# Pipelined grouped convolution and sign-matrix product: input-reload ordering, residual gating and placement of the weight conversion in the prologue

A Trainium2 kernel in raw Bass, reviewed for correctness before it was run.

## The reference

~~~python
import numpy as np
import jax
import jax.numpy as jnp
def _softmax(x, axis=-1):
    return jax.nn.softmax(x, axis=axis)
def _gelu(x):
    return jax.nn.gelu(x, approximate=True)
def _silu(x):
    return jax.nn.silu(x)
def _sigmoid(x):
    return jax.nn.sigmoid(x)
def _layernorm(x, axis=-1, eps=1e-05):
    m = jnp.mean(x, axis=axis, keepdims=True)
    v = jnp.var(x, axis=axis, keepdims=True)
    return (x - m) / jnp.sqrt(v + eps)
def _scatter_add(tgt, idx, src, axis=0):
    return tgt.at[idx].add(src)
def _segment_sum(src, seg, n):
    return jax.ops.segment_sum(src, seg, n)
kernel_name = 'mk_adaln_ffn_d1_seqx_r4_aed725'
def setup_inputs(seed: int=0):
    np.random.seed(seed)
    _w = jnp.asarray
    def _rec_inputs():
        import jax
        import jax.numpy as jnp
        _rk = jax.random.key(seed)
        x = -0.000125 + 0.9999 * jax.random.normal(jax.random.fold_in(_rk, 1), (32, 64, 1024), jnp.float32)
        _lenS = 64 - jax.random.randint(jax.random.fold_in(_rk, 7), (32,), 0, max(1, 64 // 4) + 1, jnp.int32)
        _lenS2 = 64 - jax.random.randint(jax.random.fold_in(_rk, 8), (32,), 0, max(1, 64 // 4) + 1, jnp.int32)
        cond_128 = 0.0061147 + 1.02565 * jax.random.normal(jax.random.fold_in(_rk, 11), (32, 128), jnp.float32)
        fside_S_0 = -0.022604 + 0.987366 * jax.random.normal(jax.random.fold_in(_rk, 12), (64,), jnp.float32)
        return (x, cond_128, fside_S_0)
    x, cond_128, fside_S_0 = _rec_inputs()
    def _L0_cond_setup():
        import jax, jax.numpy as jnp
        import numpy as np
        from jax import lax
        N, C_IN, L = (32, 64, 1024)
        C_OUT, K, GROUPS = (64, 9, 4)
        C_DIM, PAD, STRIDE = (128, 4, 1)
        key = jax.random.key(seed)
        k1, k2, k3, k4, k5 = jax.random.split(key, 5)
        x = jax.random.normal(k1, (N, C_IN, L), dtype=jnp.float32)
        c = jax.random.normal(k2, (N, C_DIM), dtype=jnp.float32)
        weight = jax.random.normal(k3, (C_OUT, C_IN // GROUPS, K), dtype=jnp.float32)
        c_weight = jax.random.normal(k4, (C_OUT, C_DIM), dtype=jnp.float32)
        bias = jax.random.normal(k5, (C_OUT,), dtype=jnp.float32)
        return {'x': x, 'c': c, 'weight': weight, 'c_weight': c_weight, 'bias': bias}
    _L0_cond_all = _L0_cond_setup()
    _L0_cond_in = {k: v for k, v in _L0_cond_all.items() if k in ('weight', 'c_weight')}
    del _L0_cond_all
    def _L0_ffn_setup():
        import jax, jax.numpy as jnp
        import numpy as np
        import math
        IN_DIM = 1024
        FEATURES = 1024
        BATCH, SEQ = (8, 512)
        key = jax.random.key(seed)
        kx, kk = jax.random.split(key)
        x = jax.random.normal(kx, (BATCH, SEQ, IN_DIM), dtype=jnp.float32)
        kernel = jax.random.randint(kk, (IN_DIM, FEATURES), 0, 2) > 0
        scale = jnp.asarray(1.0 / math.sqrt(IN_DIM), dtype=jnp.float32)
        return {'x': x, 'kernel': kernel, 'scale': scale}
    _L0_ffn_all = _L0_ffn_setup()
    _L0_ffn_in = {k: v for k, v in _L0_ffn_all.items() if k in ('kernel', 'scale')}
    del _L0_ffn_all
    return {'x': x, 'cond_128': cond_128, 'fside_S_0': fside_S_0, 'L0_cond_weight': _L0_cond_in['weight'], 'L0_cond_c_weight': _L0_cond_in['c_weight'], 'L0_ffn_kernel': _L0_ffn_in['kernel'], 'L0_ffn_scale': _L0_ffn_in['scale']}
def reference(x, cond_128, fside_S_0, L0_cond_weight, L0_cond_c_weight, L0_ffn_kernel, L0_ffn_scale):
    import jax
    import jax.numpy as jnp
    def _L0_cond_ref(x, c, weight, c_weight, bias):
        import jax, jax.numpy as jnp
        import numpy as np
        from jax import lax
        N, C_IN, L = (32, 64, 1024)
        C_OUT, K, GROUPS = (64, 9, 4)
        C_DIM, PAD, STRIDE = (128, 4, 1)
        out = lax.conv_general_dilated(x, weight, window_strides=(STRIDE,), padding=[(PAD, PAD)], dimension_numbers=('NCH', 'OIH', 'NCH'), feature_group_count=GROUPS)
        ctx = jnp.einsum('nd,od->no', c, c_weight)
        out = out + ctx[:, :, None] + bias[None, :, None]
        return out
    def _L0_ffn_ref(x, kernel, scale):
        import jax, jax.numpy as jnp
        import numpy as np
        import math
        IN_DIM = 1024
        FEATURES = 1024
        BATCH, SEQ = (8, 512)
        w = kernel.astype(x.dtype) * 2.0 - 1.0
        return scale * jnp.einsum('bsi,if->bsf', x, w)
    x = x + _L0_ffn_ref(_L0_cond_ref(x, cond_128, L0_cond_weight, L0_cond_c_weight, fside_S_0), L0_ffn_kernel, L0_ffn_scale)
    return x
_drawn_inputs = setup_inputs
def setup_inputs(seed=0):
    import zlib
    import numpy as np
    out = dict(_drawn_inputs(seed))
    spreads = {}
    factors = {}
    for name, (base, spread) in spreads.items():
        noise = np.random.default_rng([zlib.crc32(name.encode()), seed]).standard_normal(out[name].shape)
        drawn = base * np.exp(spread * noise) if base else spread * noise
        out[name] = jnp.asarray(drawn.astype(out[name].dtype))
    for name, factor in factors.items():
        out[name] = (out[name] * factor).astype(out[name].dtype)
    return out
~~~

## The kernel before

This version deadlocked:

~~~text
DeadlockException: Deadlock detected!
simulate(): machine quiescent with 14 timeline(s) still parked — deadlock:
  core 0 I-1088: parked on SemWait { wait: SyncWait { sync_type: semaphore, id: 96, ant_name: Some("barrier_Pool_Activation_PE_DVE_SP_gather"), wait_mode: sem_ge_imm, wait_value: Some(4), wait_reg: None }, receive_overhead_ns: 8 }
  core 0 I-178: parked on SemWait { wait: SyncWait { sync_type: semaphore, id: 124, ant_name: Some("t1_done"), wait_mode: sem_ge_imm, wait_value: Some(3), wait_reg: None }, receive_overhead_ns: 8 }
  core 0 I-180: parked on DeviceAcquire { device: Engine { engine: Activation, component: WAIT_STAGE }, role: OTHER, parts: DeviceParts { mask: 65535, mode: 0 } }
  core 0 I-182: parked on DeviceAcquire { device: Engine { engine: Activation, component: WAIT_STAGE }, role: OTHER, parts: DeviceParts { mask: 65535, mode: 0 } }
  core 0 I-184: parked on DeviceAcquire { device: Engine { engine: Activation, component: WAIT_STAGE }, role: OTHER, parts: DeviceParts { mask: 65535, mode: 0 } }
  core 0 I-186: parked on DeviceAcquire { device: Engine { engine: Activation, component: WAIT_STAGE }, role: OTHER, parts: DeviceParts { mask: 65535, mode: 0 } }
  core 0 I-188: parked on DeviceAcquire { device: Engine { engine: Activation, component: WAIT_STAGE }, role: OTHER, parts: DeviceParts { mask: 65535, mode: 0 } }
[cut]
~~~

~~~python
import concourse.bass as bass
from concourse import mybir
from contextlib import ExitStack
F32 = mybir.dt.float32
F32R = mybir.dt.float32r
ALU = mybir.AluOpType
ACT = mybir.ActivationFunctionType
P = 128
N, C, L = 32, 64, 1024
TAPS, PAD, GROUPS = 9, 4, 4
CG = C // GROUPS
B = P // CG
M = L // B
PAIRS = N * C // P
NG = 2 * GROUPS
HALF = NG // 2
D = 128
BANK = 512
FH = L // BANK
KP = TAPS + 2 * (B - 1)
def conv_product_kernel(nc, x, cond, bias, weight, c_weight, w_bool, scale, out):
    x_pairs = x.rearrange("(j a) c l -> j (a c) l", a=2)
    out_pairs = out.rearrange("(j a) c l -> j (a c) l", a=2)
    ctx = ExitStack()
    with ctx:
        def sb(name, shape, dt=F32):
            return ctx.enter_context(nc.sbuf_tensor(name, shape, dt))
        def ps(name, shape):
            return ctx.enter_context(nc.psum_tensor(name, shape, F32))
        def sem(name):
            return ctx.enter_context(nc.semaphore(name))
        ident = sb("ident", [P, P])
        ones = sb("ones", [P, P], F32R)
        w_bytes = sb("w_bytes", [P, B, L], mybir.dt.uint8)
        w_sign = sb("w_sign", [P, B, L], F32R)
        w_colsum = sb("w_colsum", [P, L])
        taps_nat = sb("taps_nat", [C, CG, TAPS])
        taps_pad = sb("taps_pad", [C, KP, CG])
        toeplitz = sb("toeplitz", [P, 2, GROUPS, B, CG])
        cond_nat = sb("cond_nat", [N, D])
        cw_nat = sb("cw_nat", [C, D])
        cond_t = sb("cond_t", [D, N])
        cw_t = sb("cw_t", [D, 2, C])
        bias_col = sb("bias_col", [P, 1])
        scale_col = sb("scale_col", [P, 1])
        shift = sb("shift", [P, PAIRS])
        tail_nat = sb("tail_nat", [P, CG, PAD])
        tail_blk = sb("tail_blk", [P, B, CG])
        tail_t = sb("tail_t", [P, N * GROUPS])
        x_nat = [sb(f"x_nat{s}", [P, PAD + L]) for s in range(2)]
        x_blk = [sb(f"x_blk{s}", [P, NG, B, CG]) for s in range(2)]
        x_tr = [sb(f"x_tr{s}", [P, NG, M + 1]) for s in range(2)]
        y_hi = [sb(f"y_hi{s}", [P, B, NG, CG], F32R) for s in range(2)]
        y_lo = [sb(f"y_lo{s}", [P, B, NG, CG], F32R) for s in range(2)]
        result = sb("result", [P, PAIRS, L])
        ps_t1 = ps("ps_t1", [P, B, P])
        ps_t2 = ps("ps_t2", [P, NG, M])
        ps_conv = ps("ps_conv", [P, NG, B, CG])
        ps_out = ps("ps_out", [P, FH, BANK])
        ps_toep = ps_conv[:, :, :, :].rearrange("r a b c -> r (a b c)").rearrange(
            "r (s p g o) -> r s p g o", s=2, p=B, g=GROUPS)
        ps_cond = ps_out[:, 0, 0:N]
        ps_cw = ps_out[:, 0, N:N + C]
        ps_tail = ps_out[:, 0, P:P + N * GROUPS]
        ps_ctx = ps_out[:, 1, 0:N]
        taps_in, w_in, small_in, col_in, tail_in = map(
            sem, ("taps_in", "w_in", "small_in", "col_in", "tail_in"))
        x_in = [sem(f"x_in{s}") for s in range(2)]
        ident_zero, ident_ok, taps_zero, taps_ok, ones_ok, pads_ok, tail_ok = map(
            sem, ("ident_zero", "ident_ok", "taps_zero", "taps_ok", "ones_ok", "pads_ok", "tail_ok"))
        toep_done, toep_ok, small_done, small_ok, ctx_done, shift_ok = map(
            sem, ("toep_done", "toep_ok", "small_done", "small_ok", "ctx_done", "shift_ok"))
        w_ok_act, w_ok_dve, colsum_done, colsum_ok = map(
            sem, ("w_ok_act", "w_ok_dve", "colsum_done", "colsum_ok"))
        t1_done, t2_done, conv_done, out_done = map(sem, ("t1_done", "t2_done", "conv_done", "out_done"))
        blk_ok, tr_ok, edge_ok, hi_ok, lo_ok = map(sem, ("blk_ok", "tr_ok", "edge_ok", "hi_ok", "lo_ok"))
        residual_ok, result_ok, stored = map(sem, ("residual_ok", "result_ok", "stored"))
        block = ctx.enter_context(nc.Block())
        FIRST, LAST = 1, PAIRS - 4
        def steps(eng, step):
            for i in range(-3, FIRST):
                step(i, i % 2)
            with eng.Fori(0, (LAST + 1 - FIRST) // 2) as t:
                for u in range(2):
                    step(2 * t + (FIRST + u), (FIRST + u) % 2)
            for i in range(LAST + 1, PAIRS):
                step(i, i % 2)
        def runs(j):
            return not isinstance(j, int) or 0 <= j < PAIRS
        def at(i, n):
            return isinstance(i, int) and i == n
        def reused(j):
            return not isinstance(j, int) or j >= 2
        def x_count(j, slot):
            return 16 * (j // 2 + 1) if isinstance(j, int) else 8 * (j - slot) + 16
        def row(ap, j):
            return ap[j] if isinstance(j, int) else ap[bass.ds(j, 1)].rearrange("a p l -> (a p) l")
        def line(tile, j, lo=0, hi=L):
            if isinstance(j, int):
                return tile[:, j, lo:hi]
            return tile[:, bass.ds(j, 1), lo:hi].rearrange("p a l -> p (a l)")
        @block.sync
        def _(sp):
            sp.dma_start(taps_nat[:, :, :], weight).then_inc(taps_in, 16)
            def load(j, slot):
                src = row(x_pairs, j)
                if reused(j):
                    read_t1, read_residual = 2 * j - 2, j - 1
                    if not isinstance(j, int):
                        read_t1, read_residual = sp.snap(read_t1), sp.snap(read_residual)
                    sp.wait_ge(t1_done, read_t1)
                    sp.wait_ge(residual_ok, read_residual)
                sp.dma_start(x_nat[slot][:, PAD:PAD + L], src).then_inc(x_in[slot], 16)
            def step(i, par):
                if runs(i + 3):
                    load(i + 3, 1 - par)
                if at(i, -3):
                    sp.dma_start(w_bytes[:, :, :], w_bool.rearrange("(m p) f -> m p f", p=B)).then_inc(w_in, 16)
                if at(i, PAIRS - 1):
                    for f in range(FH):
                        half = slice(f * BANK, (f + 1) * BANK)
                        sp.wait_ge(result_ok, FH * i + f + 1)
                        sp.dma_start(out_pairs[i][:, half], result[:, i, half]).then_inc(stored, 16)
                elif runs(i):
                    sp.wait_ge(result_ok, FH * i + FH)
                    sp.dma_start(row(out_pairs, i), line(result, i)).then_inc(stored, 16)
            steps(sp, step)
            sp.wait_ge(stored, 16 * (PAIRS + 1))
        @block.gpsimd
        def _(pool):
            nc.gpsimd.memset(ident[:, :], 0.0).then_inc(ident_zero, 1)
            pool.wait_ge(ident_zero, 1)
            nc.gpsimd.affine_select(out=ident[:, :], in_=ident[:, :], compare_op=ALU.not_equal, fill=1.0,
                                    base=0, pattern=[[-1, P]], channel_multiplier=1).then_inc(ident_ok, 1)
            nc.gpsimd.memset(ones[:, :].bitcast(F32), 1.0).then_inc(ones_ok, 1)
            pool.dma_start(tail_nat[:, :, :],
                           x.rearrange("n (g c) l -> (n g) c l", g=GROUPS)[:, :, L - PAD:L]).then_inc(tail_in, 16)
            nc.gpsimd.memset(tail_blk[:, PAD:B, :], 0.0).then_inc(tail_ok, 1)
            pool.wait_ge(tail_in, 16)
            nc.gpsimd.tensor_copy(tail_blk[:, 0:PAD, :].rearrange("r q c -> r c q"),
                                  tail_nat[:, :, :]).then_inc(tail_ok, 1)
        @block.scalar
        def _(act):
            act.dma_start(cond_nat[:, :], cond).then_inc(small_in, 16)
            act.dma_start(cw_nat[:, :], c_weight).then_inc(small_in, 16)
            act.dma_start(bias_col[0:C, :], bias).then_inc(col_in, 16)
            act.dma_start(bias_col[C:P, :], bias).then_inc(col_in, 16)
            act.dma_start(scale_col[:, :], scale.to_broadcast([P, 1])).then_inc(col_in, 16)
            for s in range(2):
                act.wait_ge(toep_done, s + 1)
                nc.scalar.copy(toeplitz[:, s].rearrange("r g p o -> r p g o"), ps_toep[:, s]).then_inc(toep_ok, 1)
            def blocks_out(j, slot):
                for h in range(2):
                    act.wait_ge(t1_done, 2 * j + h + 1)
                    if reused(j) and h == 0:
                        act.wait_ge(t2_done, 2 * j - 2)
                    q = slice(h * B // 2, (h + 1) * B // 2)
                    nc.scalar.copy(x_blk[slot][:, :, q, :].rearrange("m a q c -> m q a c"),
                                   ps_t1[:, q, :].rearrange("m q (a c) -> m q a c", c=CG)).then_inc(blk_ok, 1)
            def transposed_out(j, slot):
                for h in range(2):
                    act.wait_ge(t2_done, 2 * j + h + 1)
                    if reused(j) and h == 0:
                        act.wait_ge(conv_done, 2 * j - 2)
                    a = slice(h * HALF, (h + 1) * HALF)
                    nc.scalar.copy(x_tr[slot][:, a, 0:M], ps_t2[:, a, :]).then_inc(tr_ok, 1)
            def high_part(j, slot):
                for h in range(2):
                    act.wait_ge(conv_done, 2 * j + h + 1)
                    if reused(j) and h == 0:
                        act.wait_ge(out_done, FH * (j - 1))
                    a = slice(h * HALF, (h + 1) * HALF)
                    nc.scalar.copy(y_hi[slot][:, :, a, :].rearrange("m p a o -> m a p o"),
                                   ps_conv[:, a, :, :]).then_inc(hi_ok, 1)
            def step(i, par):
                if runs(i + 2):
                    blocks_out(i + 2, par)
                if at(i, -1):
                    act.wait_ge(w_in, 16)
                    nc.scalar.activation(w_sign[:, B // 2:B, :], w_bytes[:, B // 2:B, :], ACT.Copy,
                                         bias=-1.0, scale=2.0).then_inc(w_ok_act, 1)
                if runs(i + 1):
                    high_part(i + 1, 1 - par)
                if runs(i + 2):
                    transposed_out(i + 2, par)
            steps(act, step)
        @block.vector
        def _(dve):
            nc.vector.memset(taps_pad[:, :, :], 0.0).then_inc(taps_zero, 1)
            dve.wait_ge(taps_zero, 1)
            dve.wait_ge(taps_in, 16)
            nc.vector.tensor_copy(taps_pad[:, B - 1:B - 1 + TAPS, :].rearrange("o k c -> o c k"),
                                  taps_nat[:, :, :]).then_inc(taps_ok, 1)
            for s in range(2):
                nc.vector.memset(x_nat[s][:, 0:PAD], 0.0).then_inc(pads_ok, 1)
            dve.wait_ge(small_done, 1)
            nc.vector.tensor_copy(cond_t[:, :], ps_cond)
            for s in range(2):
                nc.vector.tensor_copy(cw_t[:, s, :], ps_cw)
            nc.vector.tensor_copy(tail_t[:, :], ps_tail).then_inc(small_ok, 1)
            dve.wait_ge(w_in, 16)
            for q in range(B // 2):
                last = nc.vector.tensor_scalar(w_sign[:, q, :], w_bytes[:, q, :], 2.0, -1.0, ALU.mult, ALU.add)
            last.then_inc(w_ok_dve, 1)
            dve.wait_ge(ctx_done, 1)
            dve.wait_ge(col_in, 48)
            for s in range(2):
                h = slice(s * C, (s + 1) * C)
                nc.vector.tensor_scalar(shift[h, :], ps_ctx[h].rearrange("r (j a) -> r a j", a=2)[:, s, :],
                                        bias_col[h, :], None, ALU.add).then_inc(shift_ok, 1)
            def edge(j, slot):
                if reused(j):
                    dve.wait_ge(conv_done, 2 * j - 2)
                a = slice(j * NG, (j + 1) * NG) if isinstance(j, int) else bass.ds(j * NG, NG)
                nc.vector.tensor_copy(x_tr[slot][:, :, M], tail_t[:, a]).then_inc(edge_ok, 1)
            def low_part(j, slot):
                for h in range(2):
                    dve.wait_ge(hi_ok, 2 * j + h + 1)
                    a = slice(h * HALF, (h + 1) * HALF)
                    nc.vector.tensor_tensor(y_lo[slot][:, :, a, :].rearrange("m p a o -> m a p o"),
                                            ps_conv[:, a, :, :],
                                            y_hi[slot][:, :, a, :].bitcast(F32).rearrange("m p a o -> m a p o"),
                                            ALU.subtract).then_inc(lo_ok, 1)
            def finish(i, f):
                dve.wait_ge(out_done, FH * i + f + 1)
                dve.wait_ge(residual_ok, i + 1)
                half = line(result, i, f * BANK, (f + 1) * BANK)
                nc.vector.scalar_tensor_tensor(half, ps_out[:, f, :], scale_col[:, :], half,
                                               ALU.mult, ALU.add).then_inc(result_ok, 1)
            def residual(j, slot):
                dve.wait_ge(x_in[slot], x_count(j, slot))
                nc.vector.scalar_tensor_tensor(line(result, j), w_colsum[:, :], shift_of(j),
                                               x_nat[slot][:, PAD:PAD + L],
                                               ALU.mult, ALU.add).then_inc(residual_ok, 1)
            def shift_of(j):
                return shift[:, j:j + 1] if isinstance(j, int) else shift[:, bass.ds(j, 1)]
            def colsum_out():
                for f in range(FH):
                    dve.wait_ge(colsum_done, f + 1)
                    last = nc.vector.tensor_scalar(w_colsum[:, f * BANK:(f + 1) * BANK], ps_out[:, f, :],
                                                   scale_col[:, :], None, ALU.mult)
                    last.then_inc(colsum_ok, 1)
                dve.wait_ge(colsum_ok, FH)
                dve.wait_ge(shift_ok, 2)
            def step(i, par):
                if at(i, -3):
                    colsum_out()
                if at(i, -3) or at(i, -2):
                    edge(i + 3, 1 - par)
                if runs(i):
                    finish(i, 0)
                if runs(i + 1):
                    low_part(i + 1, 1 - par)
                if runs(i):
                    finish(i, 1)
                if runs(i + 3):
                    residual(i + 3, 1 - par)
                    if not (at(i, -3) or at(i, -2)):
                        edge(i + 3, 1 - par)
            steps(dve, step)
        @block.tensor
        def _(pe):
            pe.wait_ge(ident_ok, 1)
            pe.wait_ge(taps_ok, 1)
            for s in range(2):
                for p in range(B):
                    k = (B - 1) - p + B * s
                    last = nc.tensor.transpose(ps_toep[:, s, p].rearrange("r g o -> r (g o)"),
                                               taps_pad[:, k:k + B, :].rearrange("o k c -> o (k c)"),
                                               ident[0:C, 0:C])
                last.then_inc(toep_done, 1)
            def transpose_1(j, slot):
                pe.wait_ge(x_in[slot], x_count(j, slot))
                blocks = x_nat[slot][:, 0:B * M].rearrange("r (m q) -> r q m", q=B)
                for h in range(2):
                    if not at(j, 0):
                        pe.wait_ge(blk_ok, 2 * j - 1 + h)
                    for q in range(h * B // 2, (h + 1) * B // 2):
                        last = nc.tensor.transpose(ps_t1[:, q, :], blocks[:, q, :], ident[:, :])
                    last.then_inc(t1_done, 1)
            def transpose_2(j, slot):
                for h in range(2):
                    if h == 0:
                        pe.wait_ge(blk_ok, 2 * j + 2)
                    if not at(j, 0):
                        pe.wait_ge(tr_ok, 2 * j - 1 + h)
                    for a in range(h * HALF, (h + 1) * HALF):
                        last = nc.tensor.transpose(ps_t2[:, a, :],
                                                   x_blk[slot][:, a].rearrange("m q c -> m (q c)"), ident[:, :])
                    last.then_inc(t2_done, 1)
            def conv(j, slot):
                for h in range(2):
                    pe.wait_ge(tr_ok, 2 * j + h + 1)
                    if h == 0:
                        pe.wait_ge(edge_ok, j + 1)
                    if not at(j, 0):
                        pe.wait_ge(lo_ok, 2 * j - 1 + h)
                    for g in range(GROUPS):
                        a = h * GROUPS + g
                        for s in range(2):
                            last = nc.tensor.matmul(ps_conv[:, a].rearrange("m p o -> m (p o)"),
                                                    x_tr[slot][:, a, s:s + M],
                                                    toeplitz[:, s, g].rearrange("r p o -> r (p o)"),
                                                    start=(s == 0), stop=(s == 1))
                    last.then_inc(conv_done, 1)
            def product(i, slot, f):
                if f == 0:
                    pe.wait_ge(lo_ok, 2 * i + 2)
                if not at(i, 0):
                    pe.wait_ge(result_ok, FH * i - FH + f + 1)
                for p in range(B):
                    for part in (y_hi, y_lo):
                        last = nc.tensor.matmul(ps_out[:, f, :], part[slot][:, p].rearrange("m a o -> m (a o)"),
                                                w_sign[:, p, f * BANK:(f + 1) * BANK],
                                                start=(p == 0 and part is y_hi), stop=(p == B - 1 and part is y_lo))
                last.then_inc(out_done, 1)
            def small_transposes():
                pe.wait_ge(small_in, 32)
                pe.wait_ge(tail_ok, 2)
                nc.tensor.transpose(ps_cond, cond_nat[:, :], ident[0:N, 0:N])
                nc.tensor.transpose(ps_cw, cw_nat[:, :], ident[0:C, 0:C])
                nc.tensor.transpose(ps_tail, tail_blk[:, :, :].rearrange("r q c -> r (q c)"),
                                    ident[:, :]).then_inc(small_done, 1)
            def context():
                pe.wait_ge(small_ok, 1)
                nc.tensor.matmul(ps_ctx, cw_t[:, :, :].rearrange("d s o -> d (s o)"), cond_t[:, :],
                                 start=True, stop=True).then_inc(ctx_done, 1)
            def column_sums():
                pe.wait_ge(ones_ok, 1)
                pe.wait_ge(w_ok_dve, 1)
                pe.wait_ge(w_ok_act, 1)
                pe.wait_ge(shift_ok, 2)
                for f in range(FH):
                    for p in range(B):
                        last = nc.tensor.matmul(ps_out[:, f, :], ones[:, :], w_sign[:, p, f * BANK:(f + 1) * BANK],
                                                start=(p == 0), stop=(p == B - 1))
                    last.then_inc(colsum_done, 1)
            def step(i, par):
                if at(i, -3):
                    pe.wait_ge(pads_ok, 2)
                if at(i, 0):
                    pe.wait_ge(colsum_ok, FH)
                if runs(i):
                    product(i, par, 0)
                if at(i, -1):
                    pe.wait_ge(toep_ok, 2)
                if runs(i + 1):
                    conv(i + 1, 1 - par)
                if runs(i + 2):
                    transpose_2(i + 2, par)
                if at(i, -2):
                    column_sums()
                if runs(i):
                    product(i, par, 1)
                if runs(i + 3):
                    transpose_1(i + 3, 1 - par)
                if at(i, -3):
                    small_transposes()
                    context()
            steps(pe, step)
    return nc
def kernel(x, cond_128, fside_S_0, L0_cond_weight, L0_cond_c_weight, L0_ffn_kernel, L0_ffn_scale):
    import numpy as np
    import concourse.bacc as bacc
    from concourse.bass_utils import run_bass_kernel_spmd
    nc = bacc.Bacc("TRN2", target_bir_lowering=False, num_devices=1)
    arrays = {
        "x": np.ascontiguousarray(x),
        "cond": np.ascontiguousarray(cond_128),
        "bias": np.ascontiguousarray(fside_S_0).reshape(C, 1),
        "weight": np.ascontiguousarray(L0_cond_weight),
        "c_weight": np.ascontiguousarray(L0_cond_c_weight),
        "w_bool": np.ascontiguousarray(L0_ffn_kernel).view(np.uint8),
        "scale": np.ascontiguousarray(L0_ffn_scale).reshape(1, 1),
    }
    args = [nc.dram_tensor(name, a.shape, mybir.dt.from_np(a.dtype), kind="ExternalInput").ap()
            for name, a in arrays.items()]
    out = nc.dram_tensor("out", (N, C, L), F32, kind="ExternalOutput").ap()
    conv_product_kernel(nc, *args, out)
    r = run_bass_kernel_spmd(nc, [arrays], core_ids=[0])
    return r.results[0]["out"]
~~~

## The change

The kernel computes `x + scale * (conv(x) + ctx + bias) @ W` for 16 pairs of batch rows. It transposes each row block twice, runs a Toeplitz convolution on the PE, then multiplies by the ±1 matrix with a high/low fp32r split. The revision moves ScalarE's half of the weight conversion into step -2, after the second-transpose copies, so that the column sums of that step can use it. It also makes the residual wait for the first transposes, so that one wait on `residual_ok` tells the loader that both readers of an `x_nat` slot have finished.

~~~diff
--- before.py
+++ after.py
@@ -102,16 +102,11 @@
         @block.sync
         def _(sp):
             sp.dma_start(taps_nat[:, :, :], weight).then_inc(taps_in, 16)
             def load(j, slot):
-                src = row(x_pairs, j)
                 if reused(j):
-                    read_t1, read_residual = 2 * j - 2, j - 1
-                    if not isinstance(j, int):
-                        read_t1, read_residual = sp.snap(read_t1), sp.snap(read_residual)
-                    sp.wait_ge(t1_done, read_t1)
-                    sp.wait_ge(residual_ok, read_residual)
-                sp.dma_start(x_nat[slot][:, PAD:PAD + L], src).then_inc(x_in[slot], 16)
+                    sp.wait_ge(residual_ok, j - 1)
+                sp.dma_start(x_nat[slot][:, PAD:PAD + L], row(x_pairs, j)).then_inc(x_in[slot], 16)
             def step(i, par):
                 if runs(i + 3):
                     load(i + 3, 1 - par)
                 if at(i, -3):
@@ -174,16 +169,16 @@
                                    ps_conv[:, a, :, :]).then_inc(hi_ok, 1)
             def step(i, par):
                 if runs(i + 2):
                     blocks_out(i + 2, par)
-                if at(i, -1):
-                    act.wait_ge(w_in, 16)
-                    nc.scalar.activation(w_sign[:, B // 2:B, :], w_bytes[:, B // 2:B, :], ACT.Copy,
-                                         bias=-1.0, scale=2.0).then_inc(w_ok_act, 1)
                 if runs(i + 1):
                     high_part(i + 1, 1 - par)
                 if runs(i + 2):
                     transposed_out(i + 2, par)
+                if at(i, -2):
+                    act.wait_ge(w_in, 16)
+                    nc.scalar.activation(w_sign[:, B // 2:B, :], w_bytes[:, B // 2:B, :], ACT.Copy,
+                                         bias=-1.0, scale=2.0).then_inc(w_ok_act, 1)
             steps(act, step)
         @block.vector
         def _(dve):
             nc.vector.memset(taps_pad[:, :, :], 0.0).then_inc(taps_zero, 1)
@@ -227,9 +222,9 @@
                 half = line(result, i, f * BANK, (f + 1) * BANK)
                 nc.vector.scalar_tensor_tensor(half, ps_out[:, f, :], scale_col[:, :], half,
                                                ALU.mult, ALU.add).then_inc(result_ok, 1)
             def residual(j, slot):
-                dve.wait_ge(x_in[slot], x_count(j, slot))
+                dve.wait_ge(t1_done, 2 * j + 2)
                 nc.vector.scalar_tensor_tensor(line(result, j), w_colsum[:, :], shift_of(j),
                                                x_nat[slot][:, PAD:PAD + L],
                                                ALU.mult, ALU.add).then_inc(residual_ok, 1)
             def shift_of(j):
~~~

## The check

The check is the build for the chip, then a run in the instruction-level simulator with its race detector on. The run must end, and the outputs must be finite and agree with the reference within bounds. The ways it can end:

A. it passes
B. a data race: two accesses to the same memory (SBUF, PSUM or DRAM) that nothing orders, a PSUM bank conflict among them
C. a semaphore race: a wait that different increments can meet, or an increment or clear that is not ordered with a wait and can change what the wait sees
D. deadlock or hang: instructions wait on each other for ever, whether the build finds the cycle, the simulator stops, or the run times out
E. NaN or inf turns up in an output or on the way
F. wrong values: finite, but they differ from the reference by more than the check allows
G. a read of memory that was never written or still holds another tile's data, or an access out of bounds
H. the build refuses the kernel: no space, an operand or instruction that the hardware rules do not allow, or a check of the builder such as low-precision accumulation
I. the chip stops the program with an error

## The review, before the run

**Prologue order, where the old version stopped.**
- PE runs `column_sums()` at step -2 and waits for `w_ok_act`. Previously ACT produced that at step -1, behind `blocks_out(1)`. That copy needs `t1_done >= 3`, and PE issues `transpose_1(1)` only after the column sums.
- ACT at step -2 now runs `blocks_out(0)` (`t1_done` 1, 2), then `transposed_out(0)` (`t2_done` 1, 2), then the conversion (`w_in`).
- PE issues `transpose_1(0)` at step -3 and `transpose_2(0)` before `column_sums()`. SP issues the `w_bytes` load at step -3 without a wait. The cycle is gone.
- `w_ok_dve` and `shift_ok` come from the DVE preamble. It needs only `taps_zero`, `taps_in`, `small_done`, `w_in`, `ctx_done` and `col_in`, all available by PE step -3.

**New residual gate, as a possible new cycle.**
- `residual(j)` waits `t1_done >= 2*j + 2`.
- `residual(0)` needs 2, from PE step -3. `residual(1)` needs 4, from PE step -2 after the column sums. DVE has already passed `shift_ok` and is reading those sums.
- `residual(2)` needs 6. `transpose_1(2)` needs `load(2)`, which needs `residual_ok >= 1`, and `blk_ok` 3 and 4 from ACT step -1.
- In general `transpose_1(i+3)` needs `load(i+3)`, which waits `residual_ok >= i+2`. That is `residual(i+1)`, run at DVE step i-2.
- SP's earlier store waits for `finish(i-1, 1)`, which DVE runs before `residual(i+2)`. No wait points forward.

**`x_nat` reuse, the place that deserves the least trust.**
- `load(j)` keeps only `sp.wait_ge(residual_ok, j - 1)`, that is, `residual(j-2)` has completed.
- That residual waited for `t1_done >= 2*(j-2)+2 = 2j-2`, exactly the dropped wait. PE's reads are therefore ordered through DVE.
- `residual` no longer waits `x_in`, but PE waited on it before the transposes that raise `t1_done`. The load is ordered before the DVE read.
- Both arguments need transitive ordering and in-order PE completion. The Trainium skill's TensorE page states that matmuls finish in program order.
- Pad columns 0:4 are disjoint from the load and covered by `pads_ok`.

**Other buffers.**
- `x_blk`: `t2_done >= 2j-2`. `x_tr`: both the ACT copy and the DVE edge wait `conv_done >= 2j-2`. They write disjoint columns 0:M and M.
- `y_hi`: `out_done >= 2(j-1)`. `y_lo` is protected through `hi_ok`.
- `result` has one line per pair and is never reused. `finish` waits `residual_ok >= i+1` for the read after write on its own engine.
- `tail_t` reaches `edge` through `small_ok`, PE, then `ctx_done`.

**PSUM.**
- Four tensors of two banks fill all eight, and each half is exactly one bank.
- `ps_t1` is refilled after `blk_ok >= 2j-1+h`, `ps_t2` after `tr_ok >= 2j-1+h`, and `ps_conv` after `lo_ok >= 2j-1+h`.
- DVE reads a conv half only after `hi_ok`, so ACT and DVE do not meet in a bank.
- `ps_out` goes from the small transposes to the column sums (`small_ok`, `shift_ok`), to products (`colsum_ok`, then `result_ok >= 2i-2+f+1`).
- Accumulation groups in one bank run one after another.

**Counts.**
- Six loop trips cover i = 1..12, and loads reach j = 15.
- `x_count` at j = 4 gives 48 in both forms; j = 5 with slot 1 also gives 48.
- `stored`: 15 full stores plus 2 halves is 17, matching `16 * (PAIRS + 1)`.
- Each slot has one load in flight, so no partial DMA count can satisfy a wait. Each compute semaphore is raised by one engine.
- Removing `snap` leaves a plain expression wait, as used on the other engines.

**Values.**
- Tap index `q + 8s - p` matches input position `8m+p+t-4`. Tail block 128 supplies positions 1020..1023 and zeros.
- `w_sign` row `8m+p` matches `y[m, p]`. Context and bias enter through `w_colsum * shift`.
- The high/low split protects fp32r accuracy, and every matmul operand is fully written.

Chances: A 85%, B 5%, C 2%, D 3%, E 0.5%, F 2.5%, G 1%, H 0.5%, I 0.5%.

Forecast: A.

## The result

The version passed the check.

## Why

**The prologue cycle is gone.** The earlier run stopped with a wait for `t1_done` at 3. On ACT, `act.wait_ge(t1_done, 2 * j + h + 1)` gives 3 only for j = 1, h = 0, which is `blocks_out(1)` in step -1. The other waiter on that semaphore then, the loader, used even values only.

In code order, old ACT ran `blocks_out(1)` first in step -1 and the conversion that raises `w_ok_act` after it. PE, in step -2, runs `transpose_2(0)`, then `column_sums()`, and `transpose_1(1)` last. So ACT waited for an increment that sits behind `column_sums()`, and `column_sums()` waited for `w_ok_act`, which sat behind ACT's wait. PE's line of the message is cut, so its half comes from the code.

The conversion now runs under `if at(i, -2):`, behind `blocks_out(0)` and `transposed_out(0)`. These need `t1_done` 1 and 2, raised by PE in step -3, and `t2_done` 1 and 2, raised by `transpose_2(0)` before `column_sums()`. Calling `column_sums()` before `transpose_2` would close a new cycle: ACT would wait for `t2_done` while PE waited for `w_ok_act` (not run).

**Reuse of `x_nat`.** An input slot has two readers, PE's first transposes and DVE's residual. The loader now waits only `sp.wait_ge(residual_ok, j - 1)`, so `residual(j-2)` has finished. That residual began after `dve.wait_ge(t1_done, 2 * j + 2)`, which for j-2 is 2j-2, the value of the dropped loader wait. The chain runs from PE through DVE to SP.

Had the loader wait gone while the residual kept its `x_in` wait, nothing would have ordered `load(3)` after `transpose_1(1)`, and it could have overwritten the slot during PE's transposes: a data race (not run). The other loads would still be ordered: `load(2)` because `residual(0)` follows the column sums, and `load(4)` onward because SP's store before it waits for a product that PE issues after those transposes. A gate of `2 * j + 1` would leave the second half of `transpose_1(1)` unordered against `load(3)` in the same way (not run).

**Data arrival for the residual.** It no longer waits for `x_in`. PE does, in `pe.wait_ge(x_in[slot], x_count(j, slot))`, before the transposes that raise `t1_done`. The next load into the slot comes only after that residual, so one load per slot is in flight and no other increment can meet PE's wait.

**The new gate makes no cycle in the steady state.** At step i, `residual(i+3)` needs `transpose_1(i+3)`, the last item of PE's step i.
- That transpose waits for `blk_ok` 2i+5 and 2i+6, raised by `blocks_out(i+2)`, ACT's first item in step i. It in turn needs `transpose_1(i+2)` from PE's step i-1.
- It also needs `load(i+3)`, which waits for `residual(i+1)`, two DVE steps back.
- PE's `product(i, par, 1)` stands before it and needs `result_ok` 2i, from `finish(i-1, 1)`, which DVE has already issued.

**Values and PSUM.** The pass shows finite output within the bounds and no race reported over the eight filled banks.

**Not settled.** The edits were run only together. No run shows whether moving the conversion alone would have passed, or whether removing `snap` mattered. The numerical margin and the run time are not shown.

## On a chip

The `cond_t` and `cw_t` copies carry no increment of their own, so PE's reads of them after `small_ok` rest on DVE finishing in order; this is read from the code and was not tried on a chip. How closely the chip's fp32r products match the simulator's, on which the `y_hi` and `y_lo` split relies, is supported by nothing shown.

## The review in hindsight

The forecast was right. Two steps decided it. The review placed ACT's conversion and PE's `column_sums()` in step order and saw that everything ACT now waits for is issued earlier. It also computed `2*(j-2)+2 = 2j-2`, which showed that the dropped loader wait was still enforced through DVE.

Two places were thinner than the conclusion. "No wait points forward" was worked out for SP, PE and DVE in the loop, but in that argument ACT's link through `blk_ok` was counted only for `transpose_1(2)`. In-order completion was supported for PE only, while `small_ok` and `w_ok_dve` also rely on it for DVE, since only the last instruction of each run carries the increment. Neither changed the outcome.

## What to carry to other kernels

When a wait is dropped because another is said to cover it, write out the semaphore value for the same buffer generation along the whole chain and see that it is at least the dropped one; here both were 2j-2. When a prologue deadlocks, list each engine's instructions in step order and place every producer before the first wait whose increment stands behind its consumer. When a gate moves to a later event, check that nothing the event needs is issued behind the gated instruction, in the prologue and in the steady loop.
